# Deformable attention, gated linear attention and a routed feed-forward block

A Trainium2 kernel in raw Bass, and a series of changes to it. Each change is traced through the code, then its result is given.

For each of B = 16 images, SP loads pixel chunks, the PE turns them, ACT and the vector engine copy them to xrow, and SP stores them as rows in the DRAM tensor scratch. Pool gathers pixel pairs from scratch into eight xg slots by computed indices, and the vector engine accumulates the weighted products into samples, counting finished groups in sampled. In sample(b) the PE, ACT and the vector engine run scores, softmax, weighted sums and tokens over NHALF = 16 steps, while rows of the next image are turned. In finish(b) the stages of END_ORDER run through a ring of PSUM banks, with ring.take waiting on the copy that frees a bank. Order between engines comes from semaphores, most of which count upward over the images.

## The inputs

The reference program's inputs, by name, type and shape:

~~~text
x: float32 [16, 256, 128, 128]
L0_tok_W_q: float32 [256, 256]
L0_tok_W_k: float32 [256, 256]
L0_tok_W_v: float32 [256, 256]
L0_tok_W_o1: float32 [256, 64]
L0_tok_b_o1: float32 [64]
L0_tok_ln_g: float32 [64]
L0_tok_ln_b: float32 [64]
L0_tok_W_o2: float32 [64, 16]
L0_tok_b_o2: float32 [16]
L0_attn_Wqkv: float32 [256, 768]
L0_attn_Wproj: float32 [256, 256]
L0_attn_bproj: float32 [256]
L0_attn_ln_g: float32 [256]
L0_attn_ln_b: float32 [256]
L0_attn_Wg1: float32 [256, 64]
L0_attn_bg1: float32 [64]
L0_attn_Wg2: float32 [64, 256]
L0_attn_bg2: float32 [256]
L0_ffn_attention_mask: float32 [8, 1, 1, 4096]
L0_ffn_wr: float32 [256, 1]
L0_ffn_br: float32 [1]
L0_ffn_w1: float32 [256, 1024]
L0_ffn_b1: float32 [1024]
L0_ffn_w2: float32 [1024, 256]
L0_ffn_b2: float32 [256]
~~~

## The kernel

This version passes the check below. Parts that the changes do not touch are left out, as marked.

~~~python
from contextlib import ExitStack
import concourse.bass as bass
from concourse import mybir
F32 = mybir.dt.float32
BF16 = mybir.dt.bfloat16
I32 = mybir.dt.int32
U32 = mybir.dt.uint32
ALU = mybir.AluOpType
ACT = mybir.ActivationFunctionType
AX = mybir.AxisListType
P = 128
B, C, H, W = 16, 256, 128, 128
PX = H * W
CH = C // P
DS = 4
NQ = (H // DS) * (W // DS)
NT = NQ // P
NH = 8
DH = C // NH
GQ = P // NH
NG = NQ // GQ
GT = P // GQ
HG = 4
NHALF = NG // HG
RING = 4
HQ = HG * GQ
FO = C // DS
HID = 4 * C
KK = NQ // 2 - 1
OFFSET_SCALE = 4.0
EPS = 1e-5
SCALE = float(DH) ** -0.5
CR = 4
CPX = CR * W
NPAIR = H // CR // 2
TPAIRS = NPAIR // 2
TC = 512
NC2 = NQ // TC
FAR = -1.0e30
CONST_COLS = {}
_at = 0
for _name, _n in (("ident", P), ("own16", P), ("group8", GT), ("head4", 4), ("lower", P), ("upper", P), ("heads", P),
                  ("refs", 2 * NG), ("qweight", NT * 4), ("qindex", NT * 2), ("same_q", P), ("far_q", P)):
    CONST_COLS[_name] = (_at, _at + _n)
    _at += _n
NCONST = _at
END_ORDER = ("norm1", "T", "xaT", "qin", "T", "qfT", "norm2", "qproj", "T", "xnT", "T", "qkv", "qhidden", "T", "ek",
             "qoff", "hgate", "ctx", "T", "qpoints", "gate", "mix", "T", "proj", "norm3", "xfT", "rank", "T", "ffn", "store")
Q_STAGES = ("qin", "qfT", "qproj", "qhidden", "qoff", "qpoints")
def build_tower(nc, x, consts, wq_t, wk, wv_t, wo1, bo1, og, ob, wo2, bo2, wqkv, wproj, bproj, ag, ab, wg1, bg1, wg2, bg2,
                wr, br, w1, b1, w2, b2, out):
    with ExitStack() as ctx:
        def sb(name, shape, dt=F32):
            return ctx.enter_context(nc.sbuf_tensor(name, shape, dt))
        def sem(name):
            return ctx.enter_context(nc.semaphore(name))
        scratch = nc.dram_tensor("pixel_rows", [B * PX, C], F32, kind="Internal").ap()
        pixel_pairs = scratch.rearrange("(a b) c -> a b c", b=2)
        K_ = sb("consts", [P, NCONST])
        def const(name):
            a, e = CONST_COLS[name]
            return K_[:, a:e]
        ident = const("ident")
        WQ = sb("WQ", [P, CH, C])
        WKP = sb("WKP", [P, NH, C])
        WV = sb("WV", [P, CH, C])
        WO1 = sb("WO1", [P, CH, FO])
        WO2 = sb("WO2", [FO, 2 * NH])
        WQKV = sb("WQKV", [P, CH, 3 * C])
        WP = sb("WP", [P, CH, C])
# ... lines 71 to 125 left out
        posi = sb("posi", [P, 2, NG], I32)
        posf = sb("posf", [P, 2, NG])
        gtf = sb("gtf", [P, 2, NG])
        frac = sb("frac", [P, 2, 2, NG])
        idxf = sb("idxf", [P, NG])
        base = sb("base", [P, 1])
        wgt = sb("wgt", [P, 4, NG])
        idx_all = sb("idx_all", [P, NG, 2], U32)
        idx_now = [sb(f"idx_now{i}", [P, GT, 2], U32) for i in range(2)]
        qidx = sb("qidx", [P, NT, 2], U32)
        smax = sb("smax", [P, 2, HG])
        nmax = sb("nmax", [P, 2, HG])
        ssum = sb("ssum", [P, 2, HG])
# ... lines 139 to 149 left out
        bank = [ctx.enter_context(nc.psum_tensor(f"bank{i}", [P, TC], F32)) for i in range(8)]
# ... lines 151 to 187 left out
        hg_done, hg_copied, gate_done, gate_copied = sem("hg_done"), sem("hg_copied"), sem("gate_done"), sem("gate_copied")
        mix_done, mix_copied, proj_done, proj_copied = sem("mix_done"), sem("mix_copied"), sem("proj_done"), sem("proj_copied")
        xf_ready, xfT_done, xfT_copied = sem("xf_ready"), sem("xfT_done"), sem("xfT_copied")
        w_ready, wrow_done, wrow_copied = sem("w_ready"), sem("wrow_done"), sem("wrow_copied")
        hid_done, hid_copied, y_done, y_copied = sem("hid_done"), sem("hid_copied"), sem("y_done"), sem("y_copied")
        out_stored = sem("out_stored")
        slots_taken = sem("slots_taken")
        filled = sem("scratch_filled")
        dve_step = sem("dve_step")
        act_step = sem("act_step")
        def end_stages(attend, query, turn):
            return [s for s in END_ORDER if (turn if s == "T" else query if s in Q_STAGES else attend)]
        def images(engine, sample, finish):
            finish(-1, attend=False, query=True, turn=True)
# ... lines 202 to 208 left out
        def quads(engine, quad):
            quad(0, first=True, last=False)
            with engine.Fori(1, NHALF // RING - 1) as u:
                quad(u, first=False, last=False)
            quad(NHALF // RING - 1, first=False, last=True)
        class Chain:
            def __init__(self, engine, s):
                self.engine, self.sem, self.n = engine, s, 0
            def step(self, ins):
                ins.then_inc(self.sem, 1)
                self.n += 1
                return self.n
            def wait(self, n=None):
                self.engine.wait_ge(self.sem, self.n if n is None else n)
            def link(self, ins):
                self.step(ins)
                self.wait()
            def clear(self):
                if self.n:
                    self.wait()
                    self.engine.sem_clear(self.sem)
                    self.n = 0
# ... lines 231 to 245 left out
        def _(sp):
            def halves(a, n):
                return a.rearrange("(k p) n -> p k n", p=P) if n else a
            for dst, src in ((K_[:], consts), (WQ[:], halves(wq_t, 1)), (qkT[:].rearrange("p a h q n -> p a (h q n)")[:, :, 0:C],
                             halves(wk, 1)), (WV[:], halves(wv_t, 1)), (WO1[:], halves(wo1, 1)), (WO2[:], wo2),
                             (WQKV[:], halves(wqkv, 1)), (WP[:], halves(wproj, 1)), (WG1[:], halves(wg1, 1)), (WG2[:], wg2),
                             (W1[:], halves(w1, 1)), (W2[:], halves(w2, 1))):
                sp.dma_start(dst, src).then_inc(loaded, 16)
            for dst, src, n in ((BO1, bo1, FO), (OG, og, FO), (OB, ob, FO), (BO2, bo2, 2 * NH), (BPROJ, bproj, C), (WR, wr, C),
                                (B2, b2, C), (BR, br, 1)):
                sp.dma_start(dst, src.rearrange("(o n) -> o n", o=1).broadcast_to([P, n])).then_inc(loaded, 16)
            for dst, src, p in ((AG, ag, P), (AB, ab, P), (BG1, bg1, FO), (BG2, bg2, P), (B1, b1, P)):
                sp.dma_start(dst, src.rearrange("(k p) -> p k", p=p), allow_slow_non_contiguous=True).then_inc(loaded, 16)
            def turn_pair(image, jj, free=True):
                pair = image * NPAIR + jj
                for i in range(2):
                    if free:
                        sp.wait_ge(rows_turned, pair * 4 + 2 * i - 2)
                    src = x[image, :, :, :].rearrange("(h p) r w -> p h (r w)", h=CH)
                    sp.dma_start(xin[i][:], src[:, :, bass.ds((jj * 2 + i) * CPX, CPX)]).then_inc(x_loaded[i], 16)
                for i in range(2):
                    sp.wait_ge(rows_act, pair * 2 + i + 1)
                    sp.wait_ge(rows_dve, pair * 2 + i + 1)
                    dst = scratch[bass.ds(image * PX + (jj * 2 + i) * CPX, CPX), :].rearrange("(r p) c -> p r c", p=P)
                    sp.dma_start(dst, xrow[i][:]).then_inc(rows_stored[i], 16)
            sp.wait_ge(ready0, 1)
            fill_rows = P * GT * 2 * 2
            with nc.sync.Fori(0, B * PX // fill_rows) as i:
                dst = scratch[bass.ds(i * fill_rows, fill_rows), :].rearrange("(p a) c -> p (a c)", p=P)
                sp.dma_start(dst, xg[:].rearrange("p s r n -> p (s r n)")).then_inc(filled, 16)
            sp.wait_ge(filled, 16 * (B * PX // fill_rows))
            turn_pair(0, 0, free=False)
            with nc.sync.Fori(1, NPAIR) as jj:
                turn_pair(0, jj)
            def sample(b, turn):
                if turn:
                    with nc.sync.Fori(TPAIRS, NPAIR) as jj:
                        turn_pair(b + 1, jj)
            def finish(b, attend, query, turn):
                n = 0
                for s in end_stages(attend, query, turn):
                    if s == "T":
                        turn_pair(b + 2, n)
                        n += 1
                    if s == "store":
                        sp.wait_ge(y_copied, (b + 1) * NT)
                        dst = out[bass.ds(b * NQ, NQ), :].rearrange("(t p) c -> p t c", p=P)
                        sp.dma_start(dst, hbuf[:]).then_inc(out_stored, 16)
            images(nc.sync, sample, finish)
            sp.wait_ge(out_stored, 16 * B)
            for i in range(2):
                sp.wait_ge(rows_stored[i], 16 * NPAIR * B)
        @block.gpsimd
        def _(pool):
            def free_slot(group):
                pool.wait_ge(sampled, group + 1)
                pool.sem_inc(slots_taken, 1)
            def gather(slot, r, index):
                nc.gpsimd.indirect_dma_start(out=xg[:, slot, r, :], out_offset=None, in_=pixel_pairs,
                                             in_offset=bass.IndirectOffsetOnAxis(ap=index, axis=1)).then_inc(gathered[slot], 16)
            def sample(b, turn):
                with nc.gpsimd.Fori(0, NT // 2) as v:
                    for i in range(2):
                        t = v * 2 + i
                        for slot in range(GT):
                            pool.wait_ge(gathered[slot], (b * (NT + 1) + t) * 32)
                        pool.wait_ge(points_ready, b + 1)
                        nc.gpsimd.tensor_copy(idx_now[i][:], idx_all[:, bass.ds(t * GT, GT), :]).then_inc(idx_copied, 1)
                        pool.wait_ge(idx_copied, b * NT + t + 1)
                        for g in range(GT):
                            free_slot(b * (NT + NG) + NT + t * GT + g)
                            for r in range(2):
                                gather(g, r, idx_now[i][:, g, r:r + 1])
            def finish(b, attend, query, turn):
                if not query:
                    return
                c = b + 1
                for i in range(2):
                    pool.wait_ge(rows_stored[i], (c + 1) * (16 * NPAIR))
                pool.wait_ge(qidx_ready, c + 1)
                for g in range(NT):
                    free_slot(c * (NT + NG) + g)
                    for r in range(2):
                        gather(g, r, qidx[:, g, r:r + 1])
            images(nc.gpsimd, sample, finish)
        @block.tensor
        def _(pe):
            mm, tr = nc.tensor.matmul, nc.tensor.transpose
            pe.wait_ge(ready0, 1)
            def turn_pair(image, jj):
                pair = image * NPAIR + jj
                for i in range(2):
                    turn_chunk(pair, i)
            def turn_chunk(pair, i):
                pe.wait_ge(x_loaded[i], pair * 16 + 16)
                for r in range(2):
                    pe.wait_ge((rows_act, rows_dve)[r], pair * 2 + i)
# ... lines 343 to 350 left out
            def sample(b, turn):
# ... lines 352 to 371 left out
                def turn_probs(k, kap):
                    pe.wait_ge(probs_ready, b * NHALF + k + 1)
                    for g in range(HG):
                        last = tr(probT_bank[:, g * P:(g + 1) * P], probs[:, 0, kap % 2, g, :], ident)
                    last.then_inc(probT_done, 1)
# ... lines 377 to 387 left out
                def weigh(k, kap):
                    pe.wait_ge(probT_copied, b * NHALF + k + 1)
                    for pr in range(2):
                        for g in range(2):
                            for h in range(CH):
                                last = mm(work_bank[pr][:, (g * CH + h) * P:(g * CH + h + 1) * P],
                                          smp[:, kap, 2 * pr + g, h * P:(h + 1) * P], probs[:, 1, kap % 2, 2 * pr + g, :],
                                          start=True, stop=True)
                        last.then_inc(acc_done, 1)
                def tokens(t):
                    pe.wait_ge(acc_copied, b * (2 * NHALF) + t * 4 + 4)
                    for n in range(NH):
                        for h in range(CH):
                            last = mm(work_bank[0][:, n * DH:(n + 1) * DH], accT[:, h, :, n], WV[:, h, n * DH:(n + 1) * DH],
                                      start=h == 0, stop=h == CH - 1)
                    last.then_inc(tok_done, 1)
# ... lines 404 to 414 left out
                        if turn:
                            turn_chunk((b + 1) * NPAIR + TPAIRS + u * 2 + kap // 2, kap % 2)
                        if have and kap % 2 == 0:
                            tokens(u * 2 + kap // 2 - 1)
                quads(nc.tensor, quad)
                turn_probs(NHALF - 1, RING - 1)
                pe.wait_ge(acc_copied, b * (2 * NHALF) + 2 * NHALF - 2)
                weigh(NHALF - 1, RING - 1)
                tokens(NT - 1)
            class Ring:
                def __init__(self):
                    self.at, self.freed = 0, [None] * len(end_banks)
                def take(self, copied, value):
                    i = self.at % len(end_banks)
                    if self.freed[i]:
                        pe.wait_ge(*self.freed[i])
                    self.at, self.freed[i] = self.at + 1, (copied, value)
                    return end_banks[i]
                def copied(self, s, value):
                    pe.wait_ge(s, value)
                    self.freed = [None if f and f[0] is s else f for f in self.freed]
                def drain(self):
                    n = len(end_banks)
                    for i in range(self.at + n - 1, self.at - 1, -1):
                        if self.freed[i % n]:
                            self.copied(*self.freed[i % n])
            def finish(b, attend, query, turn):
                ring = Ring()
                c = b + 1
                def turn_tokens(src, ready, per, done, copied, im):
                    for h in range(CH):
                        for c2 in range(NC2):
                            if h == 0:
                                pe.wait_ge(ready, im * per + (c2 + 1) * per // NC2)
                            bk = ring.take(copied, im * 4 + h * NC2 + c2 + 1)
                            for t in range(4):
                                last = tr(bk[:, t * P:(t + 1) * P], src[:, c2 * 4 + t, h * P:(h + 1) * P], ident)
                            last.then_inc(done, 1)
                def project(wt, col, src, done, copied, im, m=P):
                    for j, cc in enumerate(col):
                        for c2 in range(NC2):
                            bk = ring.take(copied, im * len(col) * NC2 + j * NC2 + c2 + 1)
                            for h in range(CH):
                                last = mm(bk[0:m, :], wt[:, h, cc:cc + m], src[:, h, c2 * TC:(c2 + 1) * TC],
                                          start=h == 0, stop=h == CH - 1)
                            last.then_inc(done, 1)
                def s_xaT():
                    pe.wait_ge(tok_copied, (b + 1) * NT)
                    turn_tokens(xa, xa_ready, NT, xaT_done, xaT_copied, b)
                def s_xnT():
                    turn_tokens(xa, xn_ready, NT, xnT_done, xnT_copied, b)
                def s_xfT():
                    turn_tokens(xa, xf_ready, NT, xfT_done, xfT_copied, b)
                def s_qfT():
                    for h in range(CH):
                        for c2 in range(NC2):
                            if h == 0:
                                pe.wait_ge(sampled, c * (NT + NG) + GT + (c2 + 1) * 4)
                            bk = ring.take(qfT_copied, c * 4 + h * NC2 + c2 + 1)
                            for t in range(4):
                                last = tr(bk[:, t * P:(t + 1) * P], sq[:, c2 * 4 + t, h * P:(h + 1) * P], ident)
                            last.then_inc(qfT_done, 1)
                def s_qproj():
                    ring.copied(qfT_copied, c * 4 + 4)
                    bk = ring.take(o1_copied, c + 1)
                    for t in range(NT):
                        for h in range(CH):
                            last = mm(bk[:, t * FO:(t + 1) * FO], qfT[:, h, t * P:(t + 1) * P], WO1[:, h, :], start=h == 0, stop=h == CH - 1)
                    last.then_inc(o1_done, 1)
                    project(WQ, (0, P), qfT, queT_done, queT_copied, c)
                def s_qkv():
                    ring.copied(xaT_copied, b * 4 + 4)
                    project(WQKV, (C, C + P), xaT, k_done, k_exped, b)
                    for v in range(NT // 2):
                        bk = ring.take(v_copied, b * 4 + v + 1)
                        for i in range(2):
                            for h in range(CH):
                                last = mm(bk[:, i * C:(i + 1) * C], xaT[:, h, (2 * v + i) * P:(2 * v + i + 1) * P],
                                          WQKV[:, h, 2 * C:3 * C], start=h == 0, stop=h == CH - 1)
                        last.then_inc(v_done, 1)
                    project(WQKV, (0, P), xaT, q_done, q_copied, b)
                def s_qhidden():
                    for c2 in range(NC2):
                        pe.wait_ge(ready0, 1)
                        pe.wait_ge(qh_ready, c + 1)
                        bk = ring.take(qhT_copied, c * 2 + c2 + 1)
                        for t in range(4):
                            last = tr(bk[0:FO, t * P:(t + 1) * P], qo2[:, c2 * 4 + t, :], ident)
                        last.then_inc(qhT_done, 1)
                def s_ek():
                    ring.copied(k_exped, b * 4 + 4)
                    for v in range(NT // 2):
                        bk = ring.take(ek_copied, b * 4 + v + 1)
                        for i in range(2):
                            for h in range(CH):
                                last = tr(bk[:, (i * CH + h) * P:(i * CH + h + 1) * P], ekT[:, h, (2 * v + i) * P:(2 * v + i + 1) * P], ident)
                        last.then_inc(ek_done, 1)
                def s_qoff():
                    ring.copied(qhT_copied, c * 2 + 2)
                    bk = ring.take(off_copied, c + 1)
                    for t in range(NT):
                        last = mm(bk[:, t * 2 * NH:(t + 1) * 2 * NH], qhT[:, t * P:(t + 1) * P], WO2[:], start=True, stop=True)
                    last.then_inc(off_done, 1)
                def s_hgate():
                    ring.copied(xnT_copied, b * 4 + 4)
                    project(WG1, (0,), xnT, hg_done, hg_copied, b, m=FO)
                def s_ctx():
                    ring.copied(v_copied, b * 4 + 4)
                    ring.copied(ek_copied, b * 4 + 4)
                    bk = ring.take(ctx_copied, b + 1)
                    for h in range(CH):
                        for t in range(NT):
                            last = mm(bk[:, h * P:(h + 1) * P], ektok[:, t, h * P:(h + 1) * P], vtok[:, t, h * P:(h + 1) * P],
                                      start=t == 0, stop=t == NT - 1)
                    last.then_inc(ctx_done, 1)
                def s_qpoints():
                    pe.wait_ge(spread_ready, c + 1)
                    bk = ring.take(pts_copied, c + 1)
                    for a in range(2):
                        for t in range(NT):
                            last = mm(bk[:, a * NG + t * GT:a * NG + (t + 1) * GT], spread[:, a, t, :], const("group8"), start=True, stop=True)
                    last.then_inc(pts_done, 1)
                def s_gate():
                    ring.copied(hg_copied, b * 2 + 2)
                    for h in range(CH):
                        for c2 in range(NC2):
                            bk = ring.take(gate_copied, b * 4 + h * NC2 + c2 + 1)
                            mm(bk[:], WG2[:, h * P:(h + 1) * P], hg[:, c2 * TC:(c2 + 1) * TC], start=True, stop=True).then_inc(gate_done, 1)
                def s_mix():
                    ring.copied(ctx_copied, b + 1)
                    ring.copied(q_copied, b * 4 + 4)
                    for h in range(CH):
                        for c2 in range(NC2):
                            bk = ring.take(mix_copied, b * 4 + h * NC2 + c2 + 1)
                            mm(bk[:], ctxm[:, h, :], qT[:, h, c2 * TC:(c2 + 1) * TC], start=True, stop=True).then_inc(mix_done, 1)
                def s_proj():
                    ring.copied(mix_copied, b * 4 + 4)
                    for v in range(NT // 2):
                        bk = ring.take(proj_copied, b * 4 + v + 1)
                        for i in range(2):
                            for h in range(CH):
                                last = mm(bk[:, i * C:(i + 1) * C], xaT[:, h, (2 * v + i) * P:(2 * v + i + 1) * P], WP[:, h, :],
                                          start=h == 0, stop=h == CH - 1)
                        last.then_inc(proj_done, 1)
                def s_rank():
                    pe.wait_ge(w_ready, b + 1)
                    for c2 in range(NC2):
                        bk = ring.take(wrow_copied, b * 2 + c2 + 1)
                        for t in range(4):
                            tt = c2 * 4 + t
                            last = tr(bk[:, t * P:(t + 1) * P], wtok[:, tt:tt + 1].broadcast_to([P, P]), ident)
                        last.then_inc(wrow_done, 1)
                def s_ffn():
                    ring.copied(xfT_copied, b * 4 + 4)
                    for c2 in range(NC2):
                        if c2:
                            ring.copied(hid_copied, b * 16 + c2 * 8)
                        for j in range(HID // P):
                            bk = ring.take(hid_copied, b * 16 + c2 * 8 + j + 1)
                            for h in range(CH):
                                last = mm(bk[:], W1[:, h, j * P:(j + 1) * P], xaT[:, h, c2 * TC:(c2 + 1) * TC], start=h == 0, stop=h == CH - 1)
                            last.then_inc(hid_done, 1)
                        ring.copied(hid_copied, b * 16 + c2 * 8 + 8)
                        for v in range(2):
                            bk = ring.take(y_copied, b * NT + c2 * 4 + 2 * v + 2)
                            for i in range(2):
                                for j in range(HID // P):
                                    last = mm(bk[:, i * C:(i + 1) * C], hid[:, j, (2 * v + i) * P:(2 * v + i + 1) * P], W2[:, j, :],
                                              start=j == 0, stop=j == HID // P - 1)
                            last.then_inc(y_done, 1)
# ... lines 585 to 597 left out
        def _(act):
            def fn(o_, i_, f, **kw):
                return nc.scalar.activation(o_, i_, f, **kw)
            act.wait_ge(ready0, 1)
            def turn_chunk(pair, i):
                pe_n = pair * 4 + 2 * i + 1
                act.wait_ge(rows_turned, pe_n)
                act.wait_ge(rows_stored[i], pair * 16)
                fn(xrow[i][:, 0:2, :], rows_bank[0][:], ACT.Copy).then_inc(rows_act, 1)
            def turn_pair(image, jj):
                for i in range(2):
                    turn_chunk(image * NPAIR + jj, i)
# ... lines 610 to 672 left out
            def finish(b, attend, query, turn):
# ... lines 674 to 689 left out
                def s_qproj():
                    for i in range(4):
                        act.wait_ge(queT_done, c * 4 + i + 1)
                        fn(queT[:, i // 2, (i % 2) * TC:(i % 2 + 1) * TC], banks("queT", i), ACT.Copy).then_inc(queT_copied, 1)
                def s_qkv():
                    for h in range(CH):
                        act.wait_ge(kmax_ready, b * 2 + h + 1)
                        if h == 0:
                            act.wait_ge(xnT_done, b * 4 + 4)
                        for c2 in range(NC2):
                            fn(ekT[:, h, c2 * TC:(c2 + 1) * TC], banks("k", h * 2 + c2), ACT.Exp, bias=knmax[:, h:h + 1],
                               accum_out=ksum[:, h, c2:c2 + 1]).then_inc(k_exped, 1)
                    for i in range(4):
                        act.wait_ge(q_done, b * 4 + i + 1)
                        fn(qT[:, i // 2, (i % 2) * TC:(i % 2 + 1) * TC], banks("q", i), ACT.Copy).then_inc(q_copied, 1)
# ... lines 705 to 717 left out
                def s_hgate():
                    for i in range(2):
                        act.wait_ge(hg_done, b * 2 + i + 1)
                        fn(hg[:, i * TC:(i + 1) * TC], banks("hg", i)[0:FO, :], ACT.Gelu, bias=BG1).then_inc(hg_copied, 1)
                def s_gate():
                    for i in range(4):
                        act.wait_ge(gate_done, b * 4 + i + 1)
                        fn(xnT[:, i // 2, (i % 2) * TC:(i % 2 + 1) * TC], banks("gate", i), ACT.Sigmoid, bias=BG2[:, i // 2:i // 2 + 1])\
                            .then_inc(gate_copied, 1)
                def s_xfT():
                    for i in range(4):
                        act.wait_ge(xfT_done, b * 4 + i + 1)
                        fn(xaT[:, i // 2, (i % 2) * TC:(i % 2 + 1) * TC], banks("xfT", i), ACT.Copy).then_inc(xfT_copied, 1)
                def s_rank():
                    for i in range(2):
                        act.wait_ge(wrow_done, b * 2 + i + 1)
                        fn(wrow[:, i * TC:(i + 1) * TC], banks("wrow", i), ACT.Copy).then_inc(wrow_copied, 1)
                def s_ffn():
                    for c2 in range(NC2):
                        if c2:
                            act.wait_ge(y_done, b * 4 + 2)
                        for j in range(HID // P):
                            act.wait_ge(hid_done, b * 16 + c2 * 8 + j + 1)
                            fn(hid[:, j, :], banks("hid", c2 * 8 + j), ACT.Gelu_apprx_tanh, bias=B1[:, j:j + 1]).then_inc(hid_copied, 1)
                banks = bank_map(end_stages(attend, query, turn))
                run = {"norm1": root(0), "norm2": root(1), "norm3": root(2), "xaT": s_xaT, "qin": s_qin, "qproj": s_qproj, "qkv": s_qkv,
# ... lines 744 to 753 left out
        def _(dve):
# ... lines 755 to 760 left out
            for n in range(NH):
                ch.step(v.tensor_scalar(WKP[:, n, :], wk_raw[:, n // 4, :], K_[:, a0 + n % 4:a0 + n % 4 + 1], None, ALU.mult))
            ch.step(v.tensor_copy(same_q[:], const("same_q")))
            ch.step(v.tensor_copy(far_q[:], const("far_q")))
            ch.step(v.memset(base[:], 0.0))
            v.tensor_copy(qidx[:], const("qindex").rearrange("p (t r) -> p t r", r=2)).then_inc(qidx_ready, 1)
            ch.link(v.memset(xg[:], 0.0))
            v.memset(cnt[:], 0.0).then_inc(ready0, 1)
            dve.wait_ge(ready0, 1)
            ch.clear()
            def turn_chunk(pair, i):
                dve.wait_ge(rows_turned, pair * 4 + 2 * i + 2)
                dve.wait_ge(rows_stored[i], pair * 16)
                v.tensor_copy(xrow[i][:, 2:4, :].rearrange("p r c -> p (r c)"), rows_bank[1][:]).then_inc(rows_dve, 1)
            def turn_pair(image, jj):
                for i in range(2):
                    turn_chunk(image * NPAIR + jj, i)
            with v.Fori(0, NPAIR) as jj:
                turn_pair(0, jj)
            def terms(groups, count):
                n0 = ch.n
                for k in range(1, 4):
                    for i, (dst, slot, w) in enumerate(groups):
# ... lines 784 to 787 left out
                        else:
                            ch.wait(n0 + len(groups) + i + 1)
                        ins = v.scalar_tensor_tensor(dst, xg[:, slot, k // 2, (k % 2) * C:(k % 2 + 1) * C], w(k), dst, ALU.mult, ALU.add)
                        if k < 3:
                            ch.step(ins)
                        else:
                            ins.then_inc(sampled, 1)
            def sample(b, turn):
                def interp(k, kap, pr):
                    gs = []
                    for g in (2 * pr, 2 * pr + 1):
                        gs.append((smp[:, kap, g, :], (kap * HG + g) % GT, lambda j, g=g: wgt[:, j, bass.ds(k * HG + g, 1)]))
                    terms(gs, b * (NT + NG) + NT + k * HG + 2 * pr)
                def copy_qk(k, kap):
                    hf = kap % 2
                    if not isinstance(k, int) or k >= 2:
                        dve.wait_ge(scores_done, b * NHALF + k - 1)
                    for h in range(CH):
                        dve.wait_ge(qk_done, b * (2 * NHALF) + k * 2 + h + 1)
                        v.tensor_copy(qkT[:, hf, h, :, :].rearrange("p q n -> p n q"),
                                      work_bank[h][:].rearrange("p (n q) -> p n q", n=NH)).then_inc(qk_copied, 1)
                def copy_probs(k, kap):
                    dve.wait_ge(probT_done, b * NHALF + k + 1)
                    if not isinstance(k, int) or k >= 2:
                        dve.wait_ge(acc_done, b * (2 * NHALF) + k * 2 - 2)
                    v.tensor_copy(probs[:, 1, kap % 2, :, :].rearrange("p g n -> p (g n)"), probT_bank[:]).then_inc(probT_copied, 1)
                def maxes(k, kap):
                    hf = kap % 2
                    dve.wait_ge(scores_done, b * NHALF + k + 1)
                    ch.link(v.reduce_max(smax[:, hf, :], score_bank[:].rearrange("p (g n) -> p g n", g=HG), AX.X))
                    v.tensor_scalar(nmax[:, hf, :], smax[:, hf, :], -SCALE, None, ALU.mult).then_inc(max_ready, 1)
                def normalise(k, kap):
                    hf = kap % 2
                    dve.wait_ge(exp_done, b * NHALF + k + 1)
                    ch.link(v.reciprocal(srec[:, hf, :], ssum[:, hf, :]))
                    pv = probs[:, 0, hf, :, :]
                    v.tensor_tensor(pv, pv, srec[:, hf, :].rearrange("p (g o) -> p g o", o=1).broadcast_to([P, HG, P]), ALU.mult)\
                        .then_inc(probs_ready, 1)
# ... lines 826 to 828 left out
                def quad(u, first, last):
# ... lines 830 to 833 left out
                    for kap in range(RING):
                        k = u * RING + kap
                        have = not (first and kap == 0)
                        more = not (last and kap == RING - 1)
                        nxt = (kap + 1) % RING
                        copy_qk(k, kap)
                        if have:
                            copy_probs(k - 1, (kap - 1) % RING)
                        maxes(k, kap)
                        if more:
                            interp(k + 1, nxt, 0)
                        if more:
                            interp(k + 1, nxt, 1)
                        normalise(k, kap)
                        if turn:
                            turn_chunk((b + 1) * NPAIR + TPAIRS + u * 2 + kap // 2, kap % 2)
                        if have and kap % 2 == 0:
                            copy_tokens(u * 2 + kap // 2 - 1)
# ... lines 852 to 855 left out
            def finish(b, attend, query, turn):
                c = b + 1
                banks = bank_map(end_stages(attend, query, turn))
                def norm(j, src, ready, prior, guard=None):
                    def run_():
                        dve.wait_ge(*prior())
# ... lines 862 to 866 left out
                        ch.wait()
                        v.tensor_scalar(var[:], mv[:, :, 1], EPS, None, ALU.add).then_inc(var_ready, 1)
                        dve.wait_ge(std_ready, b * 3 + j + 1)
                        if guard:
# ... lines 871 to 903 left out
                def s_qkv():
                    for h in range(CH):
                        dve.wait_ge(k_done, b * 4 + h * 2 + 2)
                        for c2 in range(NC2):
                            ch.step(v.reduce_max(kmax[:, h, c2:c2 + 1], banks("k", h * 2 + c2), AX.X))
                        ch.wait()
                        ch.link(v.tensor_tensor(knmax[:, h:h + 1], kmax[:, h, 0:1], kmax[:, h, 1:2], ALU.max))
                        v.tensor_scalar(knmax[:, h:h + 1], knmax[:, h:h + 1], -1.0, None, ALU.mult).then_inc(kmax_ready, 1)
                    for i in range(4):
                        dve.wait_ge(v_done, b * 4 + i + 1)
                        v.tensor_copy(vtok[:, 2 * i:2 * i + 2, :].rearrange("p t c -> p (t c)"), banks("v", i)).then_inc(v_copied, 1)
# ... lines 915 to 923 left out
                def s_ek():
                    for i in range(4):
                        dve.wait_ge(ek_done, b * 4 + i + 1)
                        v.tensor_copy(ektok[:, 2 * i:2 * i + 2, :].rearrange("p t c -> p (t c)"), banks("ek", i)).then_inc(ek_copied, 1)
                def s_qoff():
                    dve.wait_ge(off_done, c + 1)
                    v.tensor_tensor(qoff[:].rearrange("p t n a -> p t (n a)"), banks("off", 0)[:, 0:NT * 2 * NH].rearrange("p (t m) -> p t m", t=NT),
                                    BO2.rearrange("p (o m) -> p o m", o=1).broadcast_to([P, NT, 2 * NH]), ALU.add).then_inc(off_copied, 1)
                    dve.wait_ge(off_copied, c + 1)
                    ch.link(v.tensor_scalar(qoff[:].rearrange("p t n a -> p (t n a)"), qoff[:].rearrange("p t n a -> p (t n a)"),
                                            OFFSET_SCALE, None, ALU.mult))
                    own = const("own16").rearrange("p (q n) -> p q n", n=NH)
                    for a in range(2):
                        for t in range(NT):
                            dst = spread[:, a, t, :].rearrange("p (q n) -> p q n", n=NH)
                            src = qoff[:, t:t + 1, :, a].broadcast_to([P, GQ, NH])
                            ins = v.tensor_tensor(dst, src, own, ALU.mult)
                            if a == 1 and t == NT - 1:
                                ins.then_inc(spread_ready, 1)
                            else:
                                ch.step(ins)
                def s_ctx():
                    dve.wait_ge(k_exped, b * 4 + 4)
                    ch.link(v.tensor_tensor(krec[:], ksum[:, :, 0], ksum[:, :, 1], ALU.add))
                    ch.link(v.reciprocal(krec[:], krec[:]))
                    dve.wait_ge(ctx_done, b + 1)
                    for h in range(CH):
                        ins = v.scalar_tensor_tensor(ctxm[:, h, :], banks("ctx", 0)[:, h * P:(h + 1) * P], krec[:, h:h + 1], const("heads"),
                                                     ALU.mult, ALU.mult)
                        ins.then_inc(ctx_copied, 1) if h else ch.step(ins)
                def s_qpoints():
                    dve.wait_ge(pts_done, c + 1)
                    refs = const("refs").rearrange("p (a g) -> p a g", a=2)
                    v.scalar_tensor_tensor(pos[:], banks("pts", 0)[:, 0:2 * NG].rearrange("p (a g) -> p a g", a=2),
                                           2.0 / (W - 1), refs, ALU.mult, ALU.add).then_inc(pts_copied, 1)
                    dve.wait_ge(pts_copied, c + 1)
                    ch.link(v.tensor_scalar(pos[:], pos[:], 1.0, 0.5, ALU.add, ALU.mult))
# ... lines 961 to 971 left out
                    ch.link(v.scalar_tensor_tensor(idxf[:], posf[:, 1, :], float(W), posf[:, 0, :], ALU.mult, ALU.add))
                    ch.link(v.tensor_scalar(idxf[:], idxf[:], base[:], None, ALU.add))
                    dve.wait_ge(idx_copied, c * NT)
                    ch.link(v.tensor_copy(idx_all[:, :, 0], idxf[:]))
                    v.tensor_scalar(idx_all[:, :, 1], idxf[:], float(W), None, ALU.add).then_inc(points_ready, 1)
                    ch.link(v.tensor_scalar(base[:], base[:], float(PX), None, ALU.add))
                    v.tensor_scalar(qidx[:], const("qindex").rearrange("p (t r) -> p t r", r=2), base[:], None, ALU.add).then_inc(qidx_ready, 1)
                    dve.wait_ge(points_ready, c + 1)
                def s_mix():
                    for i in range(4):
                        dve.wait_ge(gate_copied, b * 4 + i + 1)
                        dve.wait_ge(mix_done, b * 4 + i + 1)
                        sl = slice((i % 2) * TC, (i % 2 + 1) * TC)
                        v.tensor_tensor(xaT[:, i // 2, sl], banks("mix", i), xnT[:, i // 2, sl], ALU.mult).then_inc(mix_copied, 1)
                def s_proj():
                    flat = hbuf[:]
                    ch.link(v.tensor_tensor(flat, flat, BPROJ.rearrange("p (o c) -> p o c", o=1).broadcast_to([P, NT, C]), ALU.add))
                    for i in range(4):
                        dve.wait_ge(proj_done, b * 4 + i + 1)
                        hv = hbuf[:, 2 * i:2 * i + 2, :].rearrange("p t c -> p (t c)")
                        v.tensor_tensor(hv, banks("proj", i), hv, ALU.add).then_inc(proj_copied, 1)
                def s_rank():
                    dve.wait_ge(xf_ready, (b + 1) * NT)
                    for t in range(NT):
                        ch.step(v.tensor_tensor_reduce(out=ytmp[:, 0, 0, :], in0=xa[:, t, :], in1=WR, scale=1.0, scalar=0.0, op0=ALU.mult,
                                                       op1=ALU.add, accum_out=wtok[:, t:t + 1]))
                        ch.wait()
                    v.tensor_scalar(wtok[:], wtok[:], BR, None, ALU.add).then_inc(w_ready, 1)
                    ch.link(v.tensor_tensor(hbuf[:], hbuf[:], xa, ALU.add))
                    dve.wait_ge(w_ready, b + 1)
# ... lines 1002 to 1014 left out
                def s_ffn():
                    for i in range(4):
                        dve.wait_ge(y_done, b * 4 + i + 1)
                        yt = ytmp[:, i % 2]
                        if i >= 2:
                            dve.wait_ge(y_copied, b * NT + 2 * i - 2)
                        ch.link(v.tensor_tensor(yt, banks("y", i).rearrange("p (t c) -> p t c", t=2),
                                                B2.rearrange("p (o c) -> p o c", o=1).broadcast_to([P, 2, C]), ALU.add))
                        for j in range(2):
                            t = 2 * i + j
                            v.scalar_tensor_tensor(hbuf[:, t, :], yt[:, j, :], wsel[:, t:t + 1], hbuf[:, t, :], ALU.mult, ALU.add)\
                                .then_inc(y_copied, 1)
# ... lines 1027 to 1073 left out
def kernel(**inputs):
# ... lines 1075 to 1077 left out
    def a(name):
        return np.asarray(inputs[name])
# ... lines 1080 to 1087 left out
    args = [nc.dram_tensor("in_" + k, v.shape, mybir.dt.from_np(v.dtype), kind="ExternalInput").ap() for k, v in arrays.items()]
    out = nc.dram_tensor("out", (B * NQ, C), F32, kind="ExternalOutput").ap()
# ... lines 1090 to 1093 left out
~~~

## The check

Each version is built for the chip and then run in the instruction-level simulator with its race detector on. The run must end, and the outputs must be finite and agree with the reference within bounds. A version can fail by a data race (a PSUM bank conflict among them), a semaphore race, a deadlock, NaN or inf, wrong values, a read of memory that it has not written, or a refusal by the build. The simulator fills memory that was never written with NaN and refuses most reads of bytes that still belong to an earlier tile.

## Change 1, to the kernel above

~~~diff
--- before.py
+++ after.py
@@ -268,12 +268,6 @@
                     sp.wait_ge(rows_dve, pair * 2 + i + 1)
                     dst = scratch[bass.ds(image * PX + (jj * 2 + i) * CPX, CPX), :].rearrange("(r p) c -> p r c", p=P)
                     sp.dma_start(dst, xrow[i][:]).then_inc(rows_stored[i], 16)
-            sp.wait_ge(ready0, 1)
-            fill_rows = P * GT * 2 * 2
-            with nc.sync.Fori(0, B * PX // fill_rows) as i:
-                dst = scratch[bass.ds(i * fill_rows, fill_rows), :].rearrange("(p a) c -> p (a c)", p=P)
-                sp.dma_start(dst, xg[:].rearrange("p s r n -> p (s r n)")).then_inc(filled, 16)
-            sp.wait_ge(filled, 16 * (B * PX // fill_rows))
             turn_pair(0, 0, free=False)
             with nc.sync.Fori(1, NPAIR) as jj:
                 turn_pair(0, jj)
@@ -298,8 +292,9 @@
         @block.gpsimd
         def _(pool):
             def free_slot(group):
-                pool.wait_ge(sampled, group + 1)
-                pool.sem_inc(slots_taken, 1)
+                value = group + 1 if isinstance(group, int) else nc.gpsimd.snap(group + 1)
+                pool.wait_ge(qidx_ready, 1)
+                pool.wait_ge(sampled, value)
             def gather(slot, r, index):
                 nc.gpsimd.indirect_dma_start(out=xg[:, slot, r, :], out_offset=None, in_=pixel_pairs,
                                              in_offset=bass.IndirectOffsetOnAxis(ap=index, axis=1)).then_inc(gathered[slot], 16)
@@ -502,7 +497,7 @@
                             last = tr(bk[0:FO, t * P:(t + 1) * P], qo2[:, c2 * 4 + t, :], ident)
                         last.then_inc(qhT_done, 1)
                 def s_ek():
-                    ring.copied(k_exped, b * 4 + 4)
+                    pe.wait_ge(k_exped, b * 4 + 4)
                     for v in range(NT // 2):
                         bk = ring.take(ek_copied, b * 4 + v + 1)
                         for i in range(2):
@@ -510,7 +505,7 @@
                                 last = tr(bk[:, (i * CH + h) * P:(i * CH + h + 1) * P], ekT[:, h, (2 * v + i) * P:(2 * v + i + 1) * P], ident)
                         last.then_inc(ek_done, 1)
                 def s_qoff():
-                    ring.copied(qhT_copied, c * 2 + 2)
+                    pe.wait_ge(qhT_copied, c * 2 + 2)
                     bk = ring.take(off_copied, c + 1)
                     for t in range(NT):
                         last = mm(bk[:, t * 2 * NH:(t + 1) * 2 * NH], qhT[:, t * P:(t + 1) * P], WO2[:], start=True, stop=True)
~~~

The zero fill of scratch is removed, free_slot waits on qidx_ready and a snapped sampled value without incrementing slots_taken, and s_ek and s_qoff use plain waits. Two things are to be checked: whether every row that gather reads through pixel_pairs has been written by turn_pair beforehand, and whether each gather is ordered after the xg memset and the last read of its slot.

An image has PX = 16384 rows, and turn_pair stores it as NPAIR = 16 pairs of two chunks of CPX = 512 rows: 16 · 2 · 512 = 16384. Each store adds 16 to rows_stored[i], so image c is complete at `(c + 1) * (16 * NPAIR)` on both semaphores. Pool's finish waits for exactly that before the qidx gathers of image c, and sample(c) follows on the same queue. base selects the image: 0.0 at setup, plus PX per image. The lines that keep an index inside its image are left out and unchanged; given that, gathers meet stored rows without the fill.

The xg memset sits in ch.link, so the vector engine waits for it before raising any rows_dve; SP's stores wait on rows_dve, and gathers on rows_stored. A slot returns every GT = 8 groups, since NT + NG = 72 = 9 · 8. sampled runs 8 ahead, as s_qfT's `GT` term shows, so group + 1 means that group − 8 has finished its last product. The snapped value is the same number.

In s_ek and s_qoff, entries left in freed name at most b * 4 + 4 on k_exped and c * 2 + 2 on qhT_copied. Both are already reached, so a later take or drain passes them.

Verdict: it passes the check.

Result: the version passed the check.

## Change 2, to the kernel above

~~~diff
--- before.py
+++ after.py
@@ -36,6 +36,7 @@
 TPAIRS = NPAIR // 2
 TC = 512
 NC2 = NQ // TC
+SLOTS = 4
 FAR = -1.0e30
 CONST_COLS = {}
 _at = 0
@@ -54,7 +55,7 @@
             return ctx.enter_context(nc.sbuf_tensor(name, shape, dt))
         def sem(name):
             return ctx.enter_context(nc.semaphore(name))
-        scratch = nc.dram_tensor("pixel_rows", [B * PX, C], F32, kind="Internal").ap()
+        scratch = nc.dram_tensor("pixel_rows", [SLOTS * PX, C], F32, kind="Internal").ap()
         pixel_pairs = scratch.rearrange("(a b) c -> a b c", b=2)
         K_ = sb("consts", [P, NCONST])
         def const(name):
@@ -129,6 +130,7 @@
         frac = sb("frac", [P, 2, 2, NG])
         idxf = sb("idxf", [P, NG])
         base = sb("base", [P, 1])
+        wrap = sb("wrap", [P, 1])
         wgt = sb("wgt", [P, 4, NG])
         idx_all = sb("idx_all", [P, NG, 2], U32)
         idx_now = [sb(f"idx_now{i}", [P, GT, 2], U32) for i in range(2)]
@@ -266,14 +268,14 @@
                 for i in range(2):
                     sp.wait_ge(rows_act, pair * 2 + i + 1)
                     sp.wait_ge(rows_dve, pair * 2 + i + 1)
-                    dst = scratch[bass.ds(image * PX + (jj * 2 + i) * CPX, CPX), :].rearrange("(r p) c -> p r c", p=P)
+                    dst = scratch[bass.ds(image % SLOTS * PX + (jj * 2 + i) * CPX, CPX), :].rearrange("(r p) c -> p r c", p=P)
                     sp.dma_start(dst, xrow[i][:]).then_inc(rows_stored[i], 16)
             sp.wait_ge(ready0, 1)
             fill_rows = P * GT * 2 * 2
-            with nc.sync.Fori(0, B * PX // fill_rows) as i:
+            with nc.sync.Fori(0, SLOTS * PX // fill_rows) as i:
                 dst = scratch[bass.ds(i * fill_rows, fill_rows), :].rearrange("(p a) c -> p (a c)", p=P)
                 sp.dma_start(dst, xg[:].rearrange("p s r n -> p (s r n)")).then_inc(filled, 16)
-            sp.wait_ge(filled, 16 * (B * PX // fill_rows))
+            sp.wait_ge(filled, 16 * (SLOTS * PX // fill_rows))
             turn_pair(0, 0, free=False)
             with nc.sync.Fori(1, NPAIR) as jj:
                 turn_pair(0, jj)
@@ -975,6 +977,8 @@
                     ch.link(v.tensor_copy(idx_all[:, :, 0], idxf[:]))
                     v.tensor_scalar(idx_all[:, :, 1], idxf[:], float(W), None, ALU.add).then_inc(points_ready, 1)
                     ch.link(v.tensor_scalar(base[:], base[:], float(PX), None, ALU.add))
+                    ch.link(v.tensor_scalar(wrap[:], base[:], float(SLOTS * PX), float(-SLOTS * PX), ALU.is_ge, ALU.mult))
+                    ch.link(v.tensor_tensor(base[:], base[:], wrap[:], ALU.add))
                     v.tensor_scalar(qidx[:], const("qindex").rearrange("p (t r) -> p t r", r=2), base[:], None, ALU.add).then_inc(qidx_ready, 1)
                     dve.wait_ge(points_ready, c + 1)
                 def s_mix():
~~~

The scratch tensor shrinks from B images to SLOTS images, with store addresses taken modulo SLOTS and base wrapped by a new wrap buffer. Two things are to be checked: whether base gives idx_all and qidx the slot where turn_pair stored that image, and whether every gather that can touch a slot's rows is ordered against the stores that overwrite them.

turn_pair stores image m from row (m % 4) · 16384. base is 0.0 at setup; s_qpoints adds it into idxf, then adds PX. wrap is −65536 once base reaches 65536 and 0 otherwise, and the linked add takes base back. It runs 0, 16384, 32768, 49152, 0, all exact in fp32, with ch.link waiting between steps. qidx for the next image and the next idxf both use the wrapped value, so index and store address name the same slot. The fill covers the tensor in 65536 / 4096 = 16 trips.

Image m + 4 overwrites image m; take 4 over 0. Its first store needs rows_dve ≥ 4 · 32 + 1, hence all of image 3's chunks, whose second half the vector engine turns in sample(2). Before sample(2), s_qpoints in finish(1) waits for idx_copied ≥ 16. Pool raises that with the copy for image 1, t = 7, issued after gathered[slot] ≥ 16 · 32 = 512 on every slot; image 0's nine gather pairs account for 288. Its reads are over before the overwrite. Image 4's own gathers wait for rows_stored[i] ≥ 5 · 256 = 1280.

Verdict: it passes the check.

Result: the version passed the check.

## Change 3, to the kernel above

~~~diff
--- before.py
+++ after.py
@@ -764,7 +764,6 @@
             ch.step(v.tensor_copy(far_q[:], const("far_q")))
             ch.step(v.memset(base[:], 0.0))
             v.tensor_copy(qidx[:], const("qindex").rearrange("p (t r) -> p t r", r=2)).then_inc(qidx_ready, 1)
-            ch.link(v.memset(xg[:], 0.0))
             v.memset(cnt[:], 0.0).then_inc(ready0, 1)
             dve.wait_ge(ready0, 1)
             ch.clear()
@@ -839,9 +838,9 @@
                         copy_qk(k, kap)
                         if have:
                             copy_probs(k - 1, (kap - 1) % RING)
-                        maxes(k, kap)
                         if more:
                             interp(k + 1, nxt, 0)
+                        maxes(k, kap)
                         if more:
                             interp(k + 1, nxt, 1)
                         normalise(k, kap)
~~~

The linked memset of xg before ready0 is removed, and the vector engine runs interp(k + 1, nxt, 0) before maxes(k, kap). Two things are to be checked: whether interp's waits can be met before maxes(k, kap) signals max_ready, and whether every byte of xg has been written before its first reader on any engine, the fill of scratch included.

In quad, maxes(k, kap) raises max_ready and interp(k + 1, nxt, 0) calls terms; both belong to sample(b). The vector engine gets there only after its image-0 loop, whose first turn_chunk waits for rows_turned ≥ 2. The PE turns that chunk after x_loaded[0] ≥ 16, which SP's `turn_pair(0, 0, free=False)` supplies. SP's fill loop and its wait on filled stand before that call, so the new order in quad is not reached until the fill is over.

SP waits for ready0 ≥ 1 and starts 64 fill trips of 4096 rows, each a DMA whose source is all of xg: 8 slots × 2 × 512 fp32 values per partition. gather also writes xg, but it waits for rows_stored[i] ≥ 256, from stores issued after the fill. The deleted memset wrote xg ahead of ready0; now cnt's memset raises ready0 with xg untouched.

The first fill trip reads memory never written, and the simulator refuses it. turn_pair rewrites the filled rows of an image before Pool gathers from that image, so what breaks at this line is the check's rule on unwritten memory.

Verdict: it reads memory that it has not written, or goes out of bounds.

Result: the version read memory that it had not written, or went out of bounds.

~~~text
RuntimeError: Attempt to read data for sbuf tensor xg (id: 26) accessed memory that's uninitialized
~~~
